# A change to a kernel

A Trainium2 kernel in raw Bass. Each change is traced through the code before it is run; then its result is given, and at the end why.

## The inputs

From the reference program:

~~~python
kernel_name = 'mk_adj_preln_d2_adj_r2_7977ea'
_drawn_inputs = setup_inputs
def setup_inputs(seed: int=0):
    np.random.seed(seed)
    _w = jnp.asarray
    def _rec_inputs():
        import jax
        import jax.numpy as jnp
        _gk = jax.random.key(seed)
        x = -0.0005207 + 1.001 * jax.random.normal(jax.random.fold_in(_gk, 1), (8192, 128), jnp.float32)
        _a = jax.random.bernoulli(jax.random.fold_in(_gk, 2), 0.000976562, (8192, 8192))
        adj = _a.astype(jnp.int32)
        return (x, adj)
    x, adj = _rec_inputs()
    def _L0_gnn_setup():
        import jax, jax.numpy as jnp
        import numpy as np
        N, D, H = (4096, 128, 128)
        KEEP_RATIO = 0.5
        TEMP = 1.0
        COS_EPS = 0.0001
        NEG = -9000000000000000.0
        def _cos_normalize(x):
            n = jnp.linalg.norm(x, axis=-1, keepdims=True)
            return x / jnp.maximum(n, COS_EPS)
        key = jax.random.key(seed)
        k1, k2, k3, k4 = jax.random.split(key, 4)
        features = jax.random.normal(k1, (N, D), dtype=jnp.float32)
        adj = jax.random.randint(k2, (N, N), 0, 2, dtype=jnp.int32)
        Wq = jax.random.normal(k3, (H, D), dtype=jnp.float32) * 0.001
        Wk = jax.random.normal(k4, (H, D), dtype=jnp.float32) * 0.001
        return {'features': features, 'adj': adj, 'Wq': Wq, 'Wk': Wk}
    _L0_gnn_all = _L0_gnn_setup()
    _L0_gnn_in = {k: v for k, v in _L0_gnn_all.items() if k in ('Wq', 'Wk')}
    del _L0_gnn_all
    def _L1_gnn_setup():
        import jax, jax.numpy as jnp
        import numpy as np
        N = 4096
        D_IN = 128
        D_OUT = 128
        NEG_INF = -9000000000000000.0
        key = jax.random.key(seed)
        k1, k2, k3, k4 = jax.random.split(key, 4)
        node_features = jax.random.normal(k1, (N, D_IN), dtype=jnp.float32)
        adjacency_matrix = jax.random.randint(k2, (N, N), 0, 2, dtype=jnp.int32)
        W = jax.random.normal(k3, (D_OUT, D_IN), dtype=jnp.float32) / np.sqrt(D_IN)
        b_W = jnp.zeros((D_OUT,), dtype=jnp.float32)
        a_vec = jax.random.normal(k4, (2 * D_OUT,), dtype=jnp.float32) / np.sqrt(2 * D_OUT)
        b_a = jnp.zeros((1,), dtype=jnp.float32)
        return {'node_features': node_features, 'adjacency_matrix': adjacency_matrix, 'W': W, 'b_W': b_W, 'a_vec': a_vec, 'b_a': b_a}
    _L1_gnn_all = _L1_gnn_setup()
    _L1_gnn_in = {k: v for k, v in _L1_gnn_all.items() if k in ('W', 'b_W', 'a_vec', 'b_a')}
    del _L1_gnn_all
    return {'x': x, 'adj': adj, 'L0_gnn_Wq': _L0_gnn_in['Wq'], 'L0_gnn_Wk': _L0_gnn_in['Wk'], 'L1_gnn_W': _L1_gnn_in['W'], 'L1_gnn_b_W': _L1_gnn_in['b_W'], 'L1_gnn_a_vec': _L1_gnn_in['a_vec'], 'L1_gnn_b_a': _L1_gnn_in['b_a']}
def setup_inputs(seed=0):
    import zlib
    import numpy as np
    out = dict(_drawn_inputs(seed))
    spreads = {'L1_gnn_b_W': (0.0, 0.1)}
    factors = {}
    for name, (base, spread) in spreads.items():
        noise = np.random.default_rng([zlib.crc32(name.encode()), seed]).standard_normal(out[name].shape)
        drawn = base * np.exp(spread * noise) if base else spread * noise
        out[name] = jnp.asarray(drawn.astype(out[name].dtype))
    for name, factor in factors.items():
        out[name] = (out[name] * factor).astype(out[name].dtype)
    return out
~~~

## The kernel

This version passes the check below. Parts that the changes do not touch are left out, as marked.

~~~python
import concourse.bass as bass
from concourse import mybir
from contextlib import ExitStack
class Chain:
    def __init__(self, eng, sem):
        self.eng, self.sem, self.at, self.n = eng, sem, 0, 0
    def __call__(self, instruction):
        self.n += 1
        instruction.then_inc(self.sem, 1)
        self.eng.wait_ge(self.sem, self.at + self.n)
    def add(self, instruction):
        self.n += 1
        instruction.then_inc(self.sem, 1)
        return self.n
    def wait(self, n):
        self.eng.wait_ge(self.sem, self.at + n)
    def loop(self, i, first, per):
        self.start, self.first, self.per = self.at + self.n, first, per
        self.at, self.n = self.start + (i - first) * per, 0
    def ended(self, end):
        assert self.n == self.per, (self.n, self.per)
        self.at, self.n = self.start + (end - self.first) * self.per, 0
def peel(eng, link, first, end, body):
    before = link.n if link else 0
# ... lines 25 to 32 left out
def adjacency_layers(nc, x, adj, wq, wk, w, b_w, a_vec, b_a, out):
    fp32, fp16, bf16, i32, fp8 = mybir.dt.float32, mybir.dt.float16, mybir.dt.bfloat16, mybir.dt.int32, mybir.dt.float8e4
    ALU, ACT, AX = mybir.AluOpType, mybir.ActivationFunctionType, mybir.AxisListType
    N, D = x.shape
    P = 128
# ... lines 38 to 49 left out
    S, K = 24, 5
    QT, C = 8, 27
    NQ = T // QT
    SPAN = ((0, 4), (2, 8), (5, 11), (8, 14), (12, 18), (15, 21), (18, 24), (21, 27))
    GIVEN = (range(0, 4), range(4, 8), range(8, 11), range(11, 14), range(14, 18), range(18, 21), range(21, 24), range(24, 27))
    SETS = ((range(0, 2), range(2, 4)), (range(4, 6), range(6, 8)), (range(8, 11),), (range(11, 14),),
            (range(14, 16), range(16, 18)), (range(18, 21),), (range(21, 24),), (range(24, 27),))
    MOST, WIDE = 4, 6 * P
# ... lines 58 to 62 left out
    ROW = D + 2
    CODE, ID, OFF, REC = D, D + S, D + S + 1, D + S + 2
    EPS, COS_EPS, LEAK, KEEP = 1e-5, 1e-4, 0.2, 0.5
# ... lines 66 to 73 left out
    tab0 = nc.dram_tensor("tab0", (N + 1, ROW), fp32).ap()
    tab1 = nc.dram_tensor("tab1", (N + 1, ROW), fp32).ap()
# ... lines 76 to 87 left out
    ctx = ExitStack()
    with ctx:
        def sb(name, shape, dt=fp32):
            return ctx.enter_context(nc.sbuf_tensor(name, shape, dt))
        def sem(name):
            return ctx.enter_context(nc.semaphore(name))
# ... lines 94 to 99 left out
        column, checks = sb("column", [P, 1]), sb("checks", [P, 3 + 2 * QT])
# ... lines 101 to 105 left out
        wa = sb("wa", [P, ROW])
# ... lines 107 to 117 left out
        A_W = RING * PIECE + T * REC + (GR * K + CR) * ROW + CR * REC
# ... lines 119 to 127 left out
        G = [take(K * ROW).rearrange("p (s c) -> p s c", s=K) for _ in range(GR)]
        Gc = take(CR * ROW).rearrange("p (s c) -> p s c", s=CR)
        Ec = take(CR * REC).rearrange("p (s c) -> p s c", s=CR)
        ring_i = [r.bitcast(i32) for r in ring]
        ring8 = [r.bitcast(fp8).rearrange("p (n b) -> p n b", b=4)[:, :, 0] for r in ring]
        pos[0] = g_at
        hst = [take(TB * ROW).rearrange("p (s c) -> p s c", s=TB) for _ in range(HR)]
        hT = [take(TB * D).rearrange("p (s c) -> p s c", s=TB) for _ in range(2)]
        assert pos[0] <= g_at + (GR * K + CR) * ROW
        prod = [sb(f"prod{p}", [P, SLOTS, D]) for p in range(2)]
        qksq = [prod[p][:, 0:2 * TB, :] for p in range(2)]
        wraw = prod[0][:, 0:3, :].rearrange("p s c -> p (s c)")
        diag = [sb(f"diag{p}", [P, K, D]) for p in range(DR)]
        brow = prod[0][0:1, 3:5, :].rearrange("p s c -> p (s c)")[:, 0:D + 1]
        Wc = sb("Wc", [P, 9, P])
        W = [[Wc[:, c, :] for c in range(6)],
             [*(Wc[:, c, :] for c in range(6, 9)), *(proj[:, c * D:(c + 1) * D] for c in range(3))]]
        meanb = Wc[:, 0, :]
        R = [sb(f"R{p}", [P, WIDE]) for p in range(2)]
        score = [sb(f"score{p}", [P, SLOTS]) for p in range(2)]
        weight = [sb(f"weight{p}", [P, SLOTS]) for p in range(4)]
        h2, hT2, tw = sb("h2", [P, 2, D]), sb("hT2", [P, 2 * D]), sb("tw", [P, 2, ROW])
        bst, mv = sb("bst", [P, TB, 6]), [sb(f"mv{p}", [P, TB, 2]) for p in range(8)]
        mv2 = [sb(f"mv2{p}", [P, 2, 2]) for p in range(2)]
        lnv, root0, newton, eps = sb("lnv", [P, 2]), sb("root0", [P, 2]), sb("newton", [P, 2]), sb("eps", [P, 1])
        eps_kept = sb("eps_kept", [P, 1])
        deviation, norm = [sb(f"deviation{p}", [P, TB]) for p in range(4)], [sb(f"norm{p}", [P, 2 * TB]) for p in range(2)]
        norm2, rnorm = [sb(f"norm2{p}", [P, 2 * TB]) for p in range(2)], [sb(f"rnorm{p}", [P, 2 * TB]) for p in range(4)]
        den = [sb(f"den{p}", [P, 1]) for p in range(2)]
        top = sb("top", [P, 2, 2, TOP])
        keys = sb("keys", [P, 2, HALF])
        edge_row = R[0][0:1, 0:2 * ROW].rearrange("p (a c) -> p a c", a=2)
        FLAT = 4 * TOP
        keyi, wi = sb("keyi", [P, FLAT], i32), sb("wi", [P, FLAT], i32)
        wpos = sb("wpos", [P, 2, 2 * TOP])
        left = [sb(f"left{r}", [P, FLAT])[:, :] for r in range(ROUNDS)]
        tbit = [sb(f"tbit{r}", [P, FLAT], i32) for r in range(ROUNDS - 1)]
        expo = [sb(f"expo{r}", [P, 2, 2 * TOP], i32) for r in range(ROUNDS - 1)]
        expo.append(keyi[:, :].rearrange("p (a s) -> p a s", a=2))
        cand = sb("cand", [P, 2, ROUNDS, 2 * TOP])
# ... lines 168 to 174 stand in the diff
        def spread(a, n):
            return a.unsqueeze(2).to_broadcast([P, a.shape[1], n])
        def repeat(a, n):
            return a.unsqueeze(1).to_broadcast([P, n, a.shape[1]])
        s_w, s_const, s_cpool, s_cdve = sem("weights_loaded"), sem("constants_made"), sem("pool_chain"), sem("const_chain")
        s_wt, s_edge, s_edged = sem("weights_multiplied"), sem("edge_rows_stored"), sem("edge_rows_made")
        s_asum, s_wcopied = sem("avec_summed"), sem("weights_copied")
        s_x = [sem(f"x_loaded_{b}") for b in range(8)]
        s_adj = [sem(f"adj_loaded_{r}") for r in range(RING)]
        s_piece = sem("piece_folded")
        def load_piece(sp, m):
            t, f = m // PIECES, m % PIECES
            sp.dma_start(ring_i[m % RING], adj_b[t // TB, t % TB, :, f * PIECE:(f + 1) * PIECE]).then_inc(s_adj[m % RING], 16)
        def loads_sync(sp):
            def load_x(b):
                sp.dma_start(res[:, 8 * b:8 * b + 8, :].rearrange("p (b s) c -> p b s c", s=TB),
                             x_b[:, 2 * b:2 * b + 2, :, :]).then_inc(s_x[b], 16)
            load_x(0)
            for k, m in enumerate((wq, wk, w)):
                sp.dma_start(wraw[:, k * D:(k + 1) * D], m).then_inc(s_w, 16)
            sp.dma_start(avec[:, 0:1], a_vec[D:2 * D].rearrange("(p o) -> p o", o=1)).then_inc(s_w, 16)
            sp.dma_start(avec[:, 1:2], a_vec[0:D].rearrange("(p o) -> p o", o=1)).then_inc(s_w, 16)
            sp.dma_start(bcol[:, :], b_w.rearrange("(p o) -> p o", o=1)).then_inc(s_w, 16)
            sp.dma_start(brow[:, 0:D], b_w.rearrange("(o p) -> o p", o=1)).then_inc(s_w, 16)
            sp.dma_start(brow[:, D:D + 1], b_a.rearrange("(o p) -> o p", o=1)).then_inc(s_w, 16)
            for b in range(1, 4):
                load_x(b)
            for m in range(RING):
                load_piece(sp, m)
            for b in range(4, 8):
                load_x(b)
            sp.wait_ge(s_edged, 1)
            for p, tab in enumerate((tab0, tab1)):
                sp.dma_start(tab[0:1, :], edge_row[:, p, :]).then_inc(s_edge, 16)
        def constants_gpsimd(pool):
            link = Chain(pool, s_cpool)
            link(nc.gpsimd.memset(ident[:, :], 0.0))
            nc.gpsimd.affine_select(out=ident[:, :], in_=ident[:, :], compare_op=ALU.not_equal,
                                    fill=1.0, base=0, pattern=[[-1, P]], channel_multiplier=1).then_inc(s_const, 1)
            nc.gpsimd.memset(column[:, :], 1.0).then_inc(s_const, 1)
# ... lines 215 to 233 left out
        def weights_tensor(pe):
            pe.wait_ge(s_const, 2)
            pe.wait_ge(s_w, 128)
            nc.tensor.transpose(ps[3][:, 0:D], wraw[:, 0:D], ident[:, :])
            nc.tensor.transpose(ps[3][:, D:2 * D], wraw[:, D:2 * D], ident[:, :])
            nc.tensor.matmul(ps[3][:, 2 * D:3 * D], wraw[:, D:2 * D], wraw[:, 0:D], start=True, stop=True).then_inc(s_wt, 1)
            nc.tensor.transpose(ps[7][:, 0:D], wraw[:, 2 * D:3 * D], ident[:, :])
            nc.tensor.matmul(ps[7][:, D:D + 2], wraw[:, 2 * D:3 * D], avec[:, :], start=True, stop=True)
            nc.tensor.matmul(ps[7][:, 2 * D:3 * D], column[0:1, 0:1].to_broadcast([1, P]), brow[0:1, 0:D], start=True, stop=True)
            pe.wait_ge(s_asum, 1)
            nc.tensor.matmul(ps[7][:, 3 * D:3 * D + 1], bcol[:, 0:1].to_broadcast([P, P]), asum[:, :], start=True, stop=False)
            nc.tensor.matmul(ps[7][:, 3 * D:3 * D + 1], column[0:1, 0:1].to_broadcast([1, P]), brow[0:1, D:D + 1], start=False,
                             stop=True).then_inc(s_wt, 1)
        def constants_vector(dve, link):
# ... lines 248 to 260 left out
            for b in range(BITS):
                nc.vector.tensor_scalar(fold[:, b, :], ident[:, :], float(1 << (POS + b + ONE8)), None,
                                        ALU.mult).then_inc(s_cdve, 1)
        MADE = 2 + HR + 2 + QT + BITS
        def weights_vector(dve):
# ... lines 266 to 268 left out
            nc.vector.tensor_scalar(proj[:, 0:2 * D], ps[3][:, 0:2 * D], 1.0 / KEEP, None, ALU.mult).then_inc(s_wcopied, 1)
            nc.vector.tensor_scalar(proj[:, 2 * D:3 * D], ps[3][:, 2 * D:3 * D], KEEP ** -2, None,
                                    ALU.mult).then_inc(s_wcopied, 1)
            dve.wait_ge(s_wt, 2)
            nc.vector.tensor_copy(wa[:, :], ps[7][:, 0:ROW]).then_inc(s_wcopied, 1)
            nc.vector.tensor_copy(bias[:, :], ps[7][:, 2 * D:3 * D]).then_inc(s_wcopied, 1)
            nc.vector.tensor_copy(c0[:, :], ps[7][:, 3 * D:3 * D + 1]).then_inc(s_wcopied, 1)
        COPIED = 5
        class Second:
# ... lines 278 to 298 left out
            def vector_stats(self, dve, link, i):
                dve.wait_ge(self.root, 2 * i + 2)
                link(nc.vector.tensor_tensor(newton[:, :], root0[:, :], root0[:, :], ALU.mult))
                link(nc.vector.scalar_tensor_tensor(out=newton[:, :], in0=mv2[i % 2][:, :, 1], scalar=EPS, in1=newton[:, :],
                                                    op0=ALU.add, op1=ALU.mult))
                link(nc.vector.tensor_scalar(newton[:, :], newton[:, :], -0.5, 1.5, ALU.mult, ALU.add))
                two = slice(2 * i, 2 * i + 2)
                link(nc.vector.tensor_tensor(rstd_all[:, two], newton[:, :], root0[:, :], ALU.mult))
                nc.vector.scalar_tensor_tensor(out=nb_all[:, two], in0=mv2[i % 2][:, :, 0], scalar=-1.0, in1=rstd_all[:, two],
                                               op0=ALU.mult, op1=ALU.mult).then_inc(self.stats, 1)
# ... lines 309 to 330 left out
            def tensor_pr(self, pe, i):
                pe.wait_ge(self.hT, i + 1)
                for p in range(2):
                    last = nc.tensor.matmul(second_ps[:, p * 256:p * 256 + ROW], hT2[:, p * D:(p + 1) * D], wa[:, :],
                                            start=True, stop=True)
                last.then_inc(self.pr, 1)
            def scalar_rows(self, act, i):
                act.wait_ge(self.pr, i + 1)
                if i >= 1:
                    act.wait_ge(self.stored, 16 * i)
                got_ps = second_ps.rearrange("p (s c) -> p s c", s=2)
                nc.scalar.activation(tw[:, :, 0:D + 1], got_ps[:, :, 0:D + 1], ACT.Copy).then_inc(self.rows, 1)
                nc.scalar.activation(s1_all[:, 2 * i:2 * i + 2], got_ps[:, :, D + 1], ACT.Identity,
                                     bias=c0[:, :]).then_inc(self.rows, 1)
                act.wait_ge(self.rows, 2 * i + 2)
                act.dma_start(self.rows_at(tab1, 2 * i, 2), tw[:, :, :]).then_inc(self.stored, 16)
            def all_stored(self, eng):
                eng.wait_ge(self.stored, 16 * PAIRS)
        s_var, s_dev, s_n2, s_nrm = sem("t0_variances"), sem("t0_deviations"), sem("t0_norms2"), sem("t0_norms")
        s_ln, s_h, s_tr, s_hT = sem("t0_stats"), sem("t0_h"), sem("t0_transposed"), sem("t0_hT")
        s_qk, s_k, s_sq, s_rows, s_kp = sem("t0_qk"), sem("t0_k"), sem("t0_squares"), sem("t0_rows"), sem("t0_keys")
        s_tst, s_kc, s_res0 = [sem(f"t0_stored_{p}") for p in range(HR)], sem("t0_keys_copied"), sem("t0_residuals")
        s_free, s_n, s_off = sem("keys_free"), sem("spill_counts"), sem("spill_offsets")
        s_took = sem("spill_offsets_taken")
        s_R, s_E, s_Eev, s_idx = sem("owner_mask"), sem("owner_rows"), sem("owner_rows_copied"), sem("shared_idx_written")
        s_own, s_last = sem("own_idx_written"), sem("last_own_gathered")
        s_g = [[sem(f"{tag}_gathered_{q}") for q in range(GR)] for tag in ("own", "spill")]
        s_prod, s_red, s_ex = sem("l0_products"), sem("l0_scores"), sem("l0_weights")
        s_dg, s_W, s_pv, s_fin = sem("l0_diag"), sem("l0_spill_weights"), sem("l0_weighted"), sem("l0_finished")
        s_ch0, s_flagT, s_flag, s_miss = sem("l0_chain"), sem("flag_transposed"), sem("flag_set"), sem("flag_columns")
        second = Second("second", block_rows_of)
        pos[0] = 0
        R1 = [take(WIDE) for _ in range(4)]
        mask = [take(WIDE // 2).bitcast(bf16) for _ in range(MASKS1)]
        sc = [take(K + WIDE) for _ in range(2)]
        WT = [take(WIDE).rearrange("p (s c) -> p s c", c=P) for _ in range(2)]
        outb = [take(D) for _ in range(4)]
        assert pos[0] <= RING * PIECE
        pos[0] = g_at
        GO = [take(K * ROW).rearrange("p (s c) -> p s c", s=K) for _ in range(GR1)]
        GS = take(CR1 * ROW).rearrange("p (s c) -> p s c", s=CR1)
        rest = [h2[:, p, :] for p in range(2)]
# ... lines 373 to 381 stand in the diff
        s_go = [*s_g[0], *s_g[1][0:GR1 - GR]]
        go_before = [16 * K * len(range(q, T, GR)) for q in range(GR)]
        go_before[(T - 1) % GR] -= 16 * (K - 3)
        go_before += [16 * sum(len(GIVEN[t % QT]) for t in range(q, T, GR)) for q in range(GR)]
        s_gs = [sem(f"l1_spill_gathered_{u}") for u in range(QT)]
        s_T, s_sc, s_ex1, s_tr1 = sem("l1_edge_scores"), sem("l1_scores"), sem("l1_exp"), sem("l1_weights_transposed")
        s_WT, s_dg1, s_pv1, s_rows1 = sem("l1_spill_weights"), sem("l1_diag"), sem("l1_weighted"), sem("l1_rows")
        s_out = [sem(f"l1_stored_{q}") for q in range(4)]
        def span(t):
            first, end = SPAN[t % QT]
            return first, end - first
        def runs(t):
            g, n = C * (t // QT) + GIVEN[t % QT][0], len(GIVEN[t % QT])
            a = min(n, CR - g % CR)
            return [(0, a, g % CR)] + ([(a, n, 0)] if a < n else [])
        def shared(t, c):
            v = t if c in GIVEN[t % QT] else t - 1
            return v, K + c - GIVEN[v % QT][0], (C * (t // QT) + c) % CR
        def paired(t):
            return sum(PAIRED) * (t // QT) + sum(PAIRED[0:t % QT])
        def sets(t):
            return sum(map(len, SETS)) * (t // QT) + sum(map(len, SETS[0:t % QT]))
        def made(t):
            return 2 * t + sum(len(runs(v)) for v in range(t))
        def red(t):
            return K * t + C * (t // QT) + GIVEN[t % QT][0]
        def spilled(t):
            return 16 * sum(len(GIVEN[v % QT]) for v in range(t % GR, t + 1, GR))
# ... lines 410 to 416 stand in the diff
            e, n = (C * (t // QT) + GIVEN[t % QT][0]) % CR1, len(GIVEN[t % QT])
            a = min(n, CR1 - e)
            return [(0, a, e)] + ([(a, n, 0)] if a < n else [])
        def spreads(t):
            return sum(len(on_ring(v)) for v in range(t))
        def masks1_scalar(act, t):
            first, n = span(t)
            r, m = R1[t % 4][:, 0:n * P], mask[t % MASKS1][:, 0:n * P]
            if t >= MASKS1:
                act.wait_ge(s_taken, taken(t - MASKS1 + 1))
            nc.scalar.activation(r, iota[:, 0:n * P], ACT.Abs, bias=middle[:, t:t + 1]).then_inc(s_R1, 1)
            act.wait_ge(s_R1, 2 * t + 1)
            nc.scalar.activation(m, r, ACT.Relu, bias=reach[:, t:t + 1], scale=OUT).then_inc(s_R1, 1)
        def lists_sync(sp):
            for t in range(T):
                sp.wait_ge(s_rows1, t + 1)
                sp.dma_start(out_b[t // TB, t % TB], outb[t % 4]).then_inc(s_out[t % 4], 16)
            for q in range(4):
                sp.wait_ge(s_out[q], 16 * (T // 4))
        def lists_gpsimd(pool):
            second.all_stored(pool)
            for t in range(T):
                (h, u), q = divmod(t, QT), t % GR1
                if t >= GR1:
                    pool.wait_ge(s_pv1, t - GR1 + 1)
                for c in GIVEN[u]:
                    pool.indirect_dma_start(
                        out=GS[:, (C * h + c) % CR1, :], out_offset=None, in_=tab1,
                        in_offset=bass.IndirectOffsetOnAxis(ap=idx_shared[:, h, c:c + 1], axis=0),
                        bounds_check=None).then_inc(s_gs[u], 16)
                for s in range(K):
                    pool.indirect_dma_start(
                        out=GO[q][:, s, :], out_offset=None, in_=tab1,
                        in_offset=bass.IndirectOffsetOnAxis(ap=idx_own[:, t, s:s + 1], axis=0),
                        bounds_check=None).then_inc(s_go[q], 16)
        def lists_tensor(pe):
            pe.wait_ge(s_hm, 1)
            nc.tensor.matmul(mean_ps[:, 0:D], hmean[:, 0:1].to_broadcast([P, P]), wa[:, 0:D], start=True,
# ... lines 455 to 464 stand in the diff
                p, (first, n) = t % 2, span(t)
                pe.wait_ge(s_ex1, t + 1)
                if t >= 1:
                    pe.wait_ge(s_WT, 2 * t)
                for c in range(n):
                    last = nc.tensor.transpose(WT_ps[c // 4][:, c % 4 * P:(c % 4 + 1) * P],
                                               sc[p][:, K + c * P:K + (c + 1) * P], ident[:, :])
                last.then_inc(s_tr1, 1)
            def weighted(t):
                p, q, h, (first, n) = t % 2, t % GR1, t // QT, span(t)
                pe.wait_ge(s_dg1, t + 1)
                pe.wait_ge(s_WT, 2 * t + 2)
                if t >= 2:
                    pe.wait_ge(s_rows1, t - 1)
                for s in range(K + n):
                    lhs = diag[p][:, s, :] if s < K else WT[p][:, s - K, :]
                    rhs = GO[q][:, s, :] if s < K else GS[:, (C * h + first + s - K) % CR1, :]
                    last = nc.tensor.matmul(out_ps[p][:, 0:ROW], lhs, rhs, start=s == 0, stop=s == K + n - 1)
                last.then_inc(s_pv1, 1)
            edge_scores(0)
            edge_scores(1)
            for t in range(T):
                transposes(t)
                if t + 2 < T:
                    edge_scores(t + 2)
                weighted(t)
        def lists_scalar(act):
            def copy_weights(t):
                p, (first, n) = t % 2, span(t)
                act.wait_ge(s_tr1, t + 1)
                if t >= 2:
                    act.wait_ge(s_pv1, t - 1)
                for b in range(2):
                    m = min(n - 4 * b, 4)
                    if m > 0:
                        last = nc.scalar.copy(WT[p][:, 4 * b:4 * b + m, :],
                                              WT_ps[b][:, 0:m * P].rearrange("p (s c) -> p s c", s=m))
                        last.then_inc(s_WT, 1 if n > 4 else 2)
            def own_weights(t):
                p, (first, n) = t % 2, span(t)
                act.wait_ge(s_sc, t + 1)
                nc.scalar.activation(sc[p][:, 0:K + n * P], sc[p][:, 0:K + n * P], ACT.Exp,
# ... lines 507 to 510 left out
                for s in range(K):
                    last = nc.scalar.activation(diag[p][:, s, :], ident[:, :], ACT.Copy, scale=sc[p][:, s:s + 1])
                last.then_inc(s_dg1, 1)
# ... lines 514 to 516 left out
                if t >= 1:
                    copy_weights(t - 1)
                if t < T:
                    own_weights(t)
                if t + AT1 < T:
                    masks1_scalar(act, t + AT1)
        def lists_vector(dve):
            link = Chain(dve, s_ch1)
            def spread_scores(t):
                h, u = divmod(t, QT)
                dve.wait_ge(s_gs[u], 16 * len(GIVEN[u]) * (h + 1))
                for a, b, e in on_ring(t):
                    nc.vector.tensor_tensor(on_diag[t % 2][:, a:b, :], repeat(ident[:, :], b - a),
                                            spread(GS[:, e:e + b - a, D], P), ALU.mult).then_inc(s_spread, 1)
            def finish(t):
                p = t % 2
                link(nc.vector.scalar_tensor_tensor(out=rest[p], in0=meanb[:, :], scalar=none_all[:, t:t + 1],
                                                    in1=res[:, t, :], op0=ALU.mult, op1=ALU.add))
                link.add(nc.vector.tensor_tensor(rest[p], rest[p], bias[:, :], ALU.add))
                dve.wait_ge(s_pv1, t + 1)
                d = share[:, p:p + 1]
                link(nc.vector.tensor_scalar(d, out_ps[p][:, ONE:ONE + 1], none_all[:, t:t + 1], None, ALU.add))
                link(nc.vector.reciprocal(d, d))
                link(nc.vector.tensor_tensor(d, d, some_all[:, t:t + 1], ALU.mult))
                if t >= 4:
                    dve.wait_ge(s_out[t % 4], 16 * (t // 4))
                nc.vector.scalar_tensor_tensor(out=outb[t % 4], in0=out_ps[p][:, 0:D], scalar=d, in1=rest[p],
                                               op0=ALU.mult, op1=ALU.add).then_inc(s_rows1, 1)
            dve.wait_ge(second.hT, PAIRS)
            nc.vector.tensor_reduce(hmean[:, :], hsum[:, :], AX.X, ALU.add).then_inc(s_hm, 1)
            dve.wait_ge(s_mean, 1)
            link(nc.vector.tensor_scalar(meanb[:, :], mean_ps[:, 0:D], 1.0 / N, None, ALU.mult))
            spread_scores(0)
            spread_scores(1)
            for t in range(T):
                p, q, (first, n) = t % 2, t % GR1, span(t)
                s1 = s1_all[:, t:t + 1]
# ... lines 554 to 573 stand in the diff
                    finish(t - 2)
                if t + 2 < T:
                    spread_scores(t + 2)
            finish(T - 2)
            finish(T - 1)
        pos[0] = 0
        wide = take(N)
        e_d = take(N)
        adj_d = e_d.bitcast(i32)
        e_t = e_d.rearrange("p (t c) -> p t c", t=T)
        feat = take(T * ROW).rearrange("p (t c) -> p t c", t=T)
        e_c, pT = [take(512) for _ in range(2)], [take(512) for _ in range(2)]
        kT, own_d, out_d = take(D), take(D), take(D)
        CH = N // 512
        NL = 8
        class Dense:
            def __init__(self, tag, over):
                self.over = over
                self.feat, self.row = sem(f"{tag}_feat"), sem(f"{tag}_row")
                self.wide_ps, self.wide, self.adj = sem(f"{tag}_wide_ps"), sem(f"{tag}_wide"), sem(f"{tag}_adj")
                if over:
                    self.stored = sem(f"{tag}_stored")
                else:
                    self.x, self.own, self.kept = sem(f"{tag}_x"), sem(f"{tag}_own"), sem(f"{tag}_keys_kept")
                    self.k_ps, self.kT = sem(f"{tag}_k_ps"), sem(f"{tag}_kT")
                self.scores, self.exp, self.masked = sem(f"{tag}_scores"), sem(f"{tag}_exp"), sem(f"{tag}_masked")
                self.blocks, self.blocks_sb, self.summed = sem(f"{tag}_blocks"), sem(f"{tag}_blocks_sb"), sem(f"{tag}_summed")
                self.rows, self.chain = sem(f"{tag}_rows"), sem(f"{tag}_chain")
            def sync(self, sp):
                tab = tab1 if self.over else tab0
                if not self.over:
                    for b in range(NB):
                        sp.dma_start(kp_tab[b * TB * P:(b + 1) * TB * P, :].rearrange("(p s) c -> p s c", s=TB),
                                     owner[:, b * TB:(b + 1) * TB, 0:D]).then_inc(self.kept, 16)
                    sp.wait_ge(self.kept, 16 * NB)
                    for b in range(NL):
                        sp.dma_start(res[:, b * 8:(b + 1) * 8, :], x_t[:, b * 8:(b + 1) * 8, :]).then_inc(self.x, 16)
# ... lines 611 to 617 left out
                def tile(t, first):
# ... lines 619 to 624 left out
                    else:
                        sp.dma_start(own_d, kp_t[bass.ds(t, 1)].rearrange("o p c -> (o p) c")).then_inc(self.own, 16)
# ... lines 627 to 630 left out
            def tensor(self, pe):
                pe.wait_ge(self.row, 16 if self.over else NL)
                for c in range(CH):
                    if c >= 2:
                        pe.wait_ge(self.wide, c - 1)
                    if self.over:
                        last = nc.tensor.matmul(ps[c % 2], column[0:1, 0:1].to_broadcast([1, P]), e_d[0:1, c * 512:(c + 1) * 512], start=True, stop=True)
                    else:
                        for s in range(4):
                            last = nc.tensor.transpose(ps[c % 2][:, s * P:(s + 1) * P], e_t[:, 4 * c + s, :], ident[:, :])
# ... lines 641 to 643 left out
                def tile(t, first):
                    if not self.over:
                        pe.wait_ge(self.own, 16 * (t + 1))
                        nc.tensor.transpose(ps[7][:, 0:P], own_d, ident[:, :]).then_inc(self.k_ps, 1)
                        pe.wait_ge(self.kT, t + 1)
                        for c in range(CH):
                            if not first or c >= 4:
                                pe.wait_ge(self.exp, CH * t + c - 3)
                            nc.tensor.matmul(ps[c % 4], kT, wide[:, c * 512:(c + 1) * 512], start=True,
# ... lines 653 to 655 left out
                    def add_up(c):
                        pe.wait_ge(self.blocks_sb, CH * t + c + 1)
                        for s in range(4):
                            last = nc.tensor.matmul(ps[6][:, 0:D], pT[c % 2][:, s * P:(s + 1) * P], feat[:, 4 * c + s, 0:D],
                                                    start=c == 0 and s == 0, stop=c == CH - 1 and s == 3)
                        last.then_inc(self.summed, 1)
                    for c in range(CH):
                        pe.wait_ge(self.masked, t + 1 if self.over else CH * t + c + 1)
                        for s in range(4):
                            a = c * 512 + s * P
                            last = nc.tensor.transpose(ps[4 + c % 2][:, s * P:(s + 1) * P], e_d[:, a:a + P], ident[:, :])
# ... lines 667 to 672 left out
            def scalar(self, act):
                def tile(t, first):
# ... lines 675 to 677 left out
                    else:
                        for c in range(CH):
# ... lines 680 to 682 left out
                            nc.scalar.activation(e_c[c % 2], ps[c % 4], ACT.Exp).then_inc(self.exp, 1)
                    for c in range(CH):
# ... lines 685 to 687 left out
                        nc.scalar.copy(pT[c % 2], ps[4 + c % 2]).then_inc(self.blocks_sb, 1)
                peel(act, None, 0, T, tile)
                act.wait_ge(self.rows, T)
            def vector(self, dve):
                link = Chain(dve, self.chain)
                if not self.over:
                    dve.wait_ge(self.feat, 16 * NL)
                    for b in range(NL):
                        eight = slice(8 * b, 8 * b + 8)
                        nc.vector.tensor_tensor(e_t[:, eight, :], feat[:, eight, 0:D], spread(feat[:, eight, RN], D),
                                                ALU.mult).then_inc(self.row, 1)
                for c in range(CH):
                    dve.wait_ge(self.wide_ps, c + 1)
                    nc.vector.tensor_copy(wide[:, c * 512:(c + 1) * 512], ps[c % 2]).then_inc(self.wide, 1)
# ... lines 702 to 707 left out
                def first_layer(t, first):
                    dve.wait_ge(self.k_ps, t + 1)
                    nc.vector.tensor_copy(kT, ps[7][:, 0:P]).then_inc(self.kT, 1)
                    dve.wait_ge(self.adj, 16 * (t + 1))
                    for c in range(CH):
                        cols = slice(c * 512, (c + 1) * 512)
                        dve.wait_ge(self.exp, CH * t + c + 1)
                        nc.vector.tensor_tensor(e_d[:, cols], e_c[c % 2], adj_d[:, cols], ALU.mult).then_inc(self.masked, 1)
# ... lines 716 to 720 left out
                    link(nc.vector.tensor_scalar(keep, none, (1.0 - KEEP) / KEEP, 1.0, ALU.mult, ALU.add))
                    link(nc.vector.scalar_tensor_tensor(out=row(res, t), in0=row(feat, t), scalar=keep, in1=row(res, t),
                                                        op0=ALU.mult, op1=ALU.add))
                    dve.wait_ge(self.summed, CH * t + CH)
                    nc.vector.scalar_tensor_tensor(out=row(res, t), in0=ps[6][:, 0:D], scalar=den_d, in1=row(res, t),
                                                   op0=ALU.mult, op1=ALU.add).then_inc(self.rows, 1)
                def second_layer(t, first):
                    s1 = s1_all[:, bass.ds(t, 1)]
                    dve.wait_ge(self.adj, 16 * (t + 1))
                    link(nc.vector.tensor_scalar(e_d, adj_d, -1.0, DENSE_FAR, ALU.add, ALU.mult))
                    link(nc.vector.tensor_tensor(e_d, e_d, wide, ALU.add))
                    link(nc.vector.tensor_scalar(e_d, e_d, s1, None, ALU.add))
                    link(nc.vector.scalar_tensor_tensor(out=e_d, in0=e_d, scalar=LEAK, in1=e_d, op0=ALU.mult, op1=ALU.max))
                    link(nc.vector.tensor_reduce(top_s, e_d, AX.X, ALU.max))
                    nc.vector.tensor_scalar(far, top_s, -1.0, None, ALU.mult).then_inc(self.scores, 1)
# ... lines 736 to 741 left out
                    nc.vector.scalar_tensor_tensor(out=out_d, in0=ps[6][:, 0:D], scalar=den_d, in1=row(res, t),
                                                   op0=ALU.mult, op1=ALU.add).then_inc(self.rows, 1)
# ... lines 744 to 796 left out
        assert all(t <= 2 * i - 2 for at in (placed, placed_soon) for t, i in at.items())
        with nc.Block() as block:
# ... lines 799 to 807 left out
            def _(pool):
                def residuals(b):
# ... lines 810 to 813 left out
                    nc.gpsimd.tensor_tensor(owner[:, four, 0:D], owner[:, four, 0:D], spread(rk, D), ALU.mult).then_inc(s_kp, 1)
# ... lines 815 to 829 left out
                def gather_shared(t):
                    pool.wait_ge(s_idx, t + 1)
                    for c in GIVEN[t % QT]:
# ... lines 833 to 847 left out
            def _(pe):
                def transposes(b):
# ... lines 850 to 852 left out
                    for s in range(TB):
                        last = nc.tensor.transpose(ps[2 + 4 * (b % 2)][:, s * D:(s + 1) * D], hst[b % HR][:, s, 0:D],
                                                   ident[:, :])
                    last.then_inc(s_tr, 1)
                def project(b):
# ... lines 858 to 860 left out
                    for f in range(2):
                        if b >= 1:
                            pe.wait_ge(s_sq, 2 * (b - 1) + f + 1)
                        for s in range(2):
                            last = nc.tensor.matmul(ps[4 + f][:, s * 256:(s + 1) * 256], hT[b % 2][:, 2 * f + s, :],
# ... lines 866 to 869 left out
                    for s in range(TB):
                        last = nc.tensor.matmul(ps[3 + 4 * (b % 2)][:, s * D:(s + 1) * D], hT[b % 2][:, s, :],
# ... lines 872 to 886 left out
                def offsets(to, i):
# ... lines 888 to 890 left out
                    nc.tensor.matmul(to, column[:, 0:1].to_broadcast([P, P]), spilled_to[:, q, u:u + 2],
                                     start=False, stop=True).then_inc(s_off, 1)
                def owners(t):
# ... lines 894 to 896 left out
                    for g, chunks in enumerate(SETS[t % QT], sets(t)):
                        if g >= 2:
                            pe.wait_ge(s_Eev, g - 1)
                        for k, c in enumerate(chunks):
                            of = [w for w in (t, t + 1) if w <= v and c in range(*SPAN[w % QT])]
                            for w in of:
                                at = c - SPAN[w % QT][0]
                                last = nc.tensor.matmul(E_ps[g % 2][:, k * REC:(k + 1) * REC], R[w % 2][:, at * P:(at + 1) * P],
                                                        owner[:, w, :], start=w == of[0], stop=w == of[-1])
                        last.then_inc(s_E, 1)
                def weighted(t):
# ... lines 908 to 912 left out
                    for j in range(n):
                        v, s, e = shared(t, SPAN[t % QT][0] + j)
                        nc.tensor.matmul(pv_ps[p][:, 0:ROW], W[p][j], Gc[:, e, :], start=j == 0, stop=False)
                    for s in range(K):
                        last = nc.tensor.matmul(pv_ps[p][:, 0:ROW], diag[t % DR][:, s, :], G[q][:, s, :], start=False,
                                                stop=s == K - 1)
                    last.then_inc(s_pv, 1)
                def weighted_last(t):
# ... lines 921 to 923 left out
                    for j in range(n):
                        v, s, e = shared(t, SPAN[t % QT][0] + j)
                        nc.tensor.matmul(pv_ps[p][:, 0:ROW], W[p][j], Gc[:, e, :], start=j == 0, stop=False)
                    for part, (a, b) in enumerate(((0, 3), (3, K))):
                        pe.wait_ge(s_dg, t + 1 + part)
                        for s in range(a, b):
                            last = nc.tensor.matmul(pv_ps[p][:, 0:ROW], diag[t % DR][:, s, :], G[q][:, s, :], start=False,
# ... lines 931 to 989 left out
            def _(act):
# ... lines 991 to 1000 left out
                def copy_hT(b):
# ... lines 1002 to 1004 left out
                    nc.scalar.copy(hT[b % 2], ps[2 + 4 * (b % 2)].rearrange("p (s c) -> p s c", s=TB)).then_inc(s_hT, 1)
                def squares(b):
                    for f in range(2):
# ... lines 1008 to 1010 left out
                        nc.scalar.activation(qksq[b % 2][:, 4 * f:4 * f + 4, :],
                                             ps[4 + f].rearrange("p (s c) -> p s c", s=4), ACT.Square).then_inc(s_sq, 1)
                def copy_keys(b):
                    act.wait_ge(s_k, b + 1)
                    nc.scalar.copy(owner[:, TB * b:TB * b + TB, 0:D],
                                   ps[3 + 4 * (b % 2)].rearrange("p (s c) -> p s c", s=TB)).then_inc(s_kc, 1)
# ... lines 1017 to 1030 left out
                def copy_owners(t):
                    if t >= GR:
                        act.wait_ge(s_W, paired(t - GR + 1))
                    for g, chunks in enumerate(SETS[t % QT], sets(t)):
# ... lines 1035 to 1042 left out
                def scores(t, first, end):
                    p, q = t % 2, t % GR
                    for s in range(first, end):
                        if s in (0, 3):
                            act.wait_ge(s_prod, made(t) + 1 + s // 3)
                        if s >= K:
                            for k, (a, b, e) in enumerate(runs(t)):
# ... lines 1050 to 1058 left out
                def slots(t):
                    return K + len(GIVEN[t % QT])
# ... lines 1061 to 1130 left out
                def last_scores(t, first, end, n):
                    act.wait_ge(s_prod, made(t) + n)
                    for s in range(first, end):
                        if s < K:
                            norm_of = G[t % GR][:, s, RN:RN + 1]
                        else:
                            norm_of = Gc[:, shared(t, GIVEN[t % QT][s - K])[2], RN:RN + 1]
# ... lines 1138 to 1179 left out
            def _(dve):
# ... lines 1181 to 1193 left out
                def stats(b):
# ... lines 1195 to 1197 left out
                    nc.vector.scalar_tensor_tensor(out=nb_all[:, four], in0=mv[b % 8][:, :, 0], scalar=-1.0,
                                                   in1=rstd_all[:, four], op0=ALU.mult, op1=ALU.mult).then_inc(s_ln, 1)
# ... lines 1200 to 1229 left out
                def decode(i):
# ... lines 1231 to 1238 left out
                    for r in range(ROUNDS):
# ... lines 1240 to 1250 left out
                        link.add(nc.vector.scalar_tensor_tensor(out=cand[:, :, r, :], in0=expo[r][:, :, :],
                                                                scalar=float(WORDS), in1=wpos[:, :, :],
                                                                op0=ALU.mult, op1=ALU.add))
# ... lines 1254 to 1257 left out
                def compact(i):
# ... lines 1259 to 1274 left out
                    link(nc.vector.scalar_tensor_tensor(out=own_fix[:, :], in0=owner[:, two, CODE], scalar=0.0,
                                                        in1=own_code[:, two], op0=ALU.is_le, op1=ALU.mult))
# ... lines 1277 to 1289 left out
                    link.add(nc.vector.tensor_scalar(reach[:, two], of, -0.5 * OUT, 0.5 * OUT, ALU.mult, ALU.add))
                    link.add(nc.vector.scalar_tensor_tensor(out=middle[:, two], in0=of, scalar=-0.5, in1=shift[:, u:u + 2],
                                                            op0=ALU.mult, op1=ALU.add))
# ... lines 1293 to 1297 left out
                def select(t):
                    h = t // QT
                    dve.wait_ge(s_Eev, sets(t + 1))
                    for a, b, e in runs(t):
                        c, f = GIVEN[t % QT][0] + a, e + b - a
                        link.add(nc.vector.tensor_tensor(sel[:, a:b], edge_at[:, c:c + b - a], Ec[:, e:f, OFF], ALU.subtract))
                    n = len(GIVEN[t % QT])
                    link.wait(link.n)
                    link(nc.vector.tensor_tensor(hit[:, 0:n, :], repeat(slot_at[:, :], n), spread(sel[:, 0:n], S), ALU.is_equal))
                    for a, b, e in runs(t):
                        link.add(nc.vector.tensor_tensor(hit[:, a:b, :], hit[:, a:b, :], Ec[:, e:e + b - a, CODE:CODE + S],
                                                         ALU.mult))
                    link.wait(link.n)
                    c = GIVEN[t % QT][0]
                    nc.vector.tensor_reduce(idx_shared[:, h, c:c + n], hit[:, 0:n, :], AX.X, ALU.max).then_inc(s_idx, 1)
                def own_products(t):
# ... lines 1314 to 1320 left out
                    for a, b in ((0, 3), (3, K)):
                        nc.vector.tensor_tensor(prod[p][:, a:b, :], G[q][:, a:b, 0:D], repeat(owner[:, t, 0:D], b - a),
                                                ALU.mult).then_inc(s_prod, 1)
                def spill_products(t):
                    p, q = t % 2, t % GR
                    dve.wait_ge(s_g[1][q], spilled(t))
                    for a, b, e in runs(t):
                        nc.vector.tensor_tensor(prod[p][:, K + a:K + b, :], Gc[:, e:e + b - a, 0:D], Ec[:, e:e + b - a, 0:D],
                                                ALU.mult).then_inc(s_prod, 1)
                def spill_weights(t):
# ... lines 1331 to 1334 left out
                    for j in range(PAIRED[t % QT]):
                        v, s, e = shared(t, SPAN[t % QT][0] + j)
                        nc.vector.tensor_scalar(W[p][j], iota[:, p * P:(p + 1) * P], Ec[:, e, ID:ID + 1],
                                                weight[v % 4][:, s:s + 1], ALU.is_equal, ALU.mult).then_inc(s_W, 1)
                def finish(t):
# ... lines 1340 to 1342 left out
                    nc.vector.scalar_tensor_tensor(out=res[:, t, :], in0=pv_ps[p][:, 0:D], scalar=den[p][:, :],
                                                   in1=res[:, t, :], op0=ALU.mult, op1=ALU.add).then_inc(s_fin, 1)
# ... lines 1345 to 1375 left out
                for t in range(-1, T):
# ... lines 1377 to 1388 left out
                    for at in (placed, placed_soon):
                        if t in at:
                            offsets(off_ps[:, 0:2], at[t])
# ... lines 1392 to 1404 left out
                    if t == T - 2:
# ... lines 1406 to 1420 left out
                        for c, bound in enumerate((float(HALF) - 1, 0.0, 0.0)):
# ... lines 1422 to 1425 left out
                def last_own_products(t, first, end, landed, n):
                    dve.wait_ge(landed, n)
                    nc.vector.tensor_tensor(prod[t % 2][:, first:end, :], G[t % GR][:, first:end, 0:D],
                                            repeat(owner[:, t, 0:D], end - first), ALU.mult).then_inc(s_prod, 1)
# ... lines 1430 to 1450 left out
def kernel(**inputs):
# ... lines 1452 to 1461 left out
    for i, (shape, dtype) in enumerate(_OUTS):
# ... lines 1463 to 1467 left out
~~~

## The check

Each version is built for the chip and then run in the instruction-level simulator with its race detector on. The run must end, and the outputs must be finite and agree with the reference within bounds. A version can fail by a data race, a semaphore race, a deadlock, NaN or inf, wrong values, a read of memory that it has not written, or a refusal by the build. The simulator fills memory that was never written with NaN and refuses most reads of bytes that still belong to an earlier tile. The race detector takes semaphore waits and drains, with what follows from them, as order. Queue order serves between TensorE's matmuls and transposes, except in the row-tile case below; on another engine it does not order a compute instruction's write after an earlier compute instruction's read, whatever the distance. It also counts as data races, when nothing orders them, two engines on one PSUM bank and 32-partition quadrant, reads included; two matmuls from different row tiles of one tiling mode into one bank and quadrant; and two Pool instructions in which different Q7 cores both read or both write the same 16 partitions, the cores being counted from each operand's start partition. A wait on an engine's compute instruction covers its earlier compute instructions. Most reads of SBUF or PSUM bytes last written under another tensor's name are refused, padding included.

## Change 1, to the kernel above

~~~diff
--- before.py
+++ after.py
@@ -168,7 +168,9 @@
         got = sb("got", [P, 2, S])
         own_fix = sb("own_fix", [P, 2])
         sel, hit = sb("sel", [P, MOST]), sb("hit", [P, MOST, S])
-        ps = [ctx.enter_context(nc.psum_tensor(f"ps{i}", [P, 512], fp32))[:, :] for i in range(8)]
+        ps = [ctx.enter_context(nc.psum_tensor(f"ps{i}", [P, 512], fp32))[:, :] for i in range(6)]
+        ps_wide = ctx.enter_context(nc.psum_tensor("ps_wide", [P, 1024], fp32))[:, :]
+        ps += [ps_wide[:, 0:512], ps_wide[:, 512:1024]]
         keys_ps = ps[0:2]
         pv_ps, E_ps, second_ps, off_ps = ps[2:4], ps[4:6], ps[6], ps[7]
         off0_ps = ps[2]
@@ -373,9 +375,10 @@
         ends = cand[:, :, :, :].rearrange("p a r s -> p (a r s)")[:, 0:T].rearrange("p (q u) -> p q u", u=QT)
         assert pos[0] - g_at <= (GR * K + CR) * ROW + CR * REC
         negm, share = sb("negm", [P, 2]), sb("share", [P, 2])
-        T_ps, WT_ps, out_ps = (ps[0], ps[1], ps[6], ps[7]), ps[2:4], ps[4:6]
+        T_ps, WT_ps, raw_ps = (ps[0], ps[1], ps[5]), ps[2:4], ps_wide
+        out_ps = [ps[4][:, 0:ROW], ps[4][:, ROW:2 * ROW]]
         on_diag = [prod[p][:, 0:MOST, :] for p in range(2)]
-        mean_ps = ps[5]
+        mean_ps = ps[4][:, 2 * ROW:2 * ROW + D]
         s_taken, s_spread = sem("l1_edge_scores_taken"), sem("l1_edge_scores_on_diagonals")
         s_hm, s_mean, s_ch1 = sem("mean_h"), sem("mean_row"), sem("l1_chain")
         s_R1 = sem("l1_owner_mask")
@@ -410,7 +413,7 @@
         def window(t):
             (first, n), g = span(t), GIVEN[t % QT]
             tail = g[0] - first
-            return ([(0, tail, (t - 1) % 4, first - GIVEN[(t - 1) % QT][0])] if tail else []) + [(tail, n, t % 4, 0)]
+            return ([(0, tail, (t - 1) % 3, first - GIVEN[(t - 1) % QT][0])] if tail else []) + [(tail, n, t % 3, 0)]
         def taken(t):
             return sum(len(window(v)) for v in range(t))
         def on_ring(t):
@@ -455,10 +458,10 @@
                              stop=True).then_inc(s_mean, 1)
             def edge_scores(t):
                 n = len(GIVEN[t % QT])
-                if t >= 4:
-                    pe.wait_ge(s_taken, taken(t - 2))
+                if t >= 3:
+                    pe.wait_ge(s_taken, taken(t - 1))
                 pe.wait_ge(s_spread, spreads(t + 1))
-                last = nc.tensor.matmul(T_ps[t % 4][:, 0:n * P], column[:, 0:1].to_broadcast([P, P]),
+                last = nc.tensor.matmul(T_ps[t % 3][:, 0:n * P], column[:, 0:1].to_broadcast([P, P]),
                                         on_diag[t % 2][:, 0:n, :], start=True, stop=True)
                 last.then_inc(s_T, 1)
             def transposes(t):
@@ -554,20 +557,20 @@
                 m = mask[t % MASKS1]
                 dve.wait_ge(s_T, t + 1)
                 dve.wait_ge(s_R1, 2 * t + 2)
-                if t >= 2:
-                    dve.wait_ge(s_tr1, t - 1)
-                    dve.wait_ge(s_dg1, t - 1)
                 link.wait(link.n)
                 for a, b, bank, at in window(t):
-                    nc.vector.scalar_tensor_tensor(out=sc[p][:, K + a * P:K + b * P], in0=T_ps[bank][:, at * P:(at + b - a) * P],
+                    nc.vector.scalar_tensor_tensor(out=raw_ps[:, K + a * P:K + b * P], in0=T_ps[bank][:, at * P:(at + b - a) * P],
                                                    scalar=s1, in1=m[:, a * P:b * P], op0=ALU.add,
                                                    op1=ALU.subtract).then_inc(s_taken, 1)
                 dve.wait_ge(s_taken, taken(t + 1))
                 dve.wait_ge(s_go[q], go_before[q] + 16 * K * (t // GR1 + 1))
-                link(nc.vector.tensor_scalar(sc[p][:, 0:K], GO[q][:, 0:K, D], s1, None, ALU.add))
-                whole = sc[p][:, 0:K + n * P]
-                link(nc.vector.scalar_tensor_tensor(out=whole, in0=whole, scalar=LEAK, in1=whole, op0=ALU.mult,
-                                                    op1=ALU.max))
+                link(nc.vector.tensor_scalar(raw_ps[:, 0:K], GO[q][:, 0:K, D], s1, None, ALU.add))
+                raw, whole = raw_ps[:, 0:K + n * P], sc[p][:, 0:K + n * P]
+                if t >= 2:
+                    dve.wait_ge(s_tr1, t - 1)
+                    dve.wait_ge(s_dg1, t - 1)
+                link(nc.vector.tensor_scalar(whole, raw, LEAK, None, ALU.mult))
+                link(nc.vector.tensor_tensor(whole, raw, whole, ALU.max))
                 link(nc.vector.tensor_reduce(negm[:, p:p + 1], whole, AX.X, ALU.max))
                 nc.vector.tensor_scalar(negm[:, p:p + 1], negm[:, p:p + 1], -1.0, None, ALU.mult).then_inc(s_sc, 1)
                 if t >= 2:
~~~

### Trace

1. The hunks, in order.
   - PSUM allocation: `ps0` to `ps5` stay, one 1024-column tensor `ps_wide` replaces banks 6 and 7, and `ps[6]`, `ps[7]` become its halves.
   - Layer-two PSUM map: `T_ps` goes from four banks to three (0, 1, 5). `raw_ps` is `ps_wide`. Both `out_ps` buffers and `mean_ps` move into `ps[4]`.
   - `window`: bank index mod 3.
   - `edge_scores`: wait from t = 3, on `taken(t - 1)`, bank `t % 3`.
   - `lists_vector`: raw scores go to `raw_ps`, the waits on `s_tr1`/`s_dg1` move later, and the leaky step becomes two instructions.

2. Allocation. Six tensors of 2048 bytes plus one of 4096 make 16384 bytes per partition, all of PSUM. The halves of `ps_wide` are 512 fp32 each, so each still lies in one bank if the tensors are placed in order from bank 0. Matmuls into `ps[6]` and `ps[7]` carry the name `ps_wide` throughout. This closes.

3. Columns in `ps[4]`. `ROW` is 130, so the buffers are 0:130 and 130:260, and `mean_ps` is 260:388, all under 512. The three are disjoint.
   Can a `start=True` matmul clear another open group? The groups on the PE are whole loops: the mean, then `weighted(0)`, then `weighted(1)`. None is interleaved with another in bank 4, and clearing touches bits, not data. Numbers stay right.

4. `mean_ps`: could `weighted(0)` write bank 4 while VectorE reads the mean? `link(nc.vector.tensor_scalar(meanb...` waits for its completion before the loop. `weighted(0)` waits `s_dg1` 1, which ScalarE gives after `s_sc` 1, given by VectorE after `meanb`. Ordered.

5. `T_ps` with three banks. `edge_scores(3)` writes bank index 0, last holding trip 0. Its readers are `window(0)` and the tail part of `window(1)`. The wait is `taken(2)`, which counts windows 0 and 1. For t=10, index 1, previous owner 7, readers `window(7)` and `window(8)`, wait `taken(9)` counting through 8. Correct.
   Within `window(t)`, indices t%3 and (t-1)%3 differ. Edge tile t+1 goes to the third bank, and tile t+2, which reuses (t-1)%3, waits for `taken(t+1)`. No collision on these banks.

6. Does the tighter wait deadlock? PE trip t issues `transposes(t)`, then `edge_scores(t + 2)` needing `taken(t+1)` and `spreads(t+3)`, then `weighted(t)`. The VectorE trip t takes window t, then does `finish(t - 2)` needing `s_pv1` t-1, from `weighted(t-2)`, then `spread_scores(t + 2)`. `weighted(t-2)` precedes PE trip t, so every wait points to earlier work. At t=0, `edge_scores(2)` has no taken wait and needs only the spread that VectorE makes in its trip 0. No cycle appears.

7. `raw_ps` legality. The widest span is K + 6·128 = 773 fp32, under 1024, crossing a bank boundary on VectorE output; the one-bank rule of the Trainium skill concerns a matmul output. Each VectorE instruction has one PSUM tensor input: the windows read `T_ps` with `m` in SBUF, and `tensor_tensor(whole, raw, whole, ALU.max)` has raw in PSUM and whole in SBUF. Outputs are fp32. The `[P,K]` column comes from `GO` in SBUF.
   `raw_ps` 0:K is written by the first `link`, and K onward by the windows, which together cover K + n·P. Every read follows its write, with the `s_taken` wait and links between.

8. Who last used `ps_wide` before `raw_ps`? `second_ps` is read by ScalarE in `scalar_rows`. Could that read overlap the first window write? The windows run after `s_T` 1, whose edge tile needs spread scores, which wait `s_gs` for gathers issued after `second.all_stored(pool)`. The stores are issued after the `rows` waits. Ordered. `off_ps` in `ps[7]` has its reads in left-out lines; VectorE's queue with its chain is not fully visible, so no finding is drawn there.

9. The moved waits. `sc[p]` is still read by ScalarE `own_weights(t-2)` and PE `transposes(t-2)`. Its first write is now `tensor_scalar(whole, raw, ...)`, and the waits `s_tr1` t-1 and `s_dg1` t-1 stand directly before it. The arithmetic max(raw, 0.2·raw) equals the old form. `raw_ps` of trip t+1 overwrites bytes whose last read was linked. Closed.

10. `out_ps` in one bank: can VectorE read half p while TensorE writes half 1-p? Before the change the halves were banks 4 and 5. Now `finish(0)` reads `out_ps[0]` after `s_pv1` ≥ 1, in VectorE trip 2. `weighted(1)` writes `out_ps[1]`, columns 130:260 of the same bank and all quadrants.
    - `weighted(1)` waits `s_dg1` 2, `s_WT` 4, and no `s_rows1`, since t < 2. `s_dg1` 2 and `s_WT` 4 need only the scores of VectorE trip 1.
    - Before it on the PE, `edge_scores(3)` waits `taken(2)` and `spreads(4)`: windows through 1, and `spread_scores(3)`, made at the end of VectorE trip 1. `finish(0)` is in trip 2, after all of these. So `weighted(1)` need not follow `finish(0)`.

11. The other direction: must `finish(0)` follow `weighted(1)`? VectorE trip 2 waits `s_T` 3 (`edge_scores(2)`, PE trip 0), `s_R1` 6 from ScalarE masks, `s_tr1` 1, `s_dg1` 1 and `s_go` for trip 2. The `s_go` gathers wait at most `s_pv1` t-GR1+1, and GR1 exceeds GR because `s_g[1][0:GR1 - GR]` supplies additional gather semaphores beyond `s_g[0]`; with GR1 at least 2 that is `weighted(0)` at latest. A mask wait through `s_taken` is VectorE's own. None covers `weighted(1)`.

12. A middle trip, t=20: `weighted(20)` waits `s_rows1` 19, so `finish(18)` is done. `finish(19)` sits in VectorE trip 21, needs `s_pv1` 20 only, and reads bank 4 columns 130:260 while `weighted(20)` writes 0:130. At the end, `finish(T-2)` and `weighted(T-1)` stand the same way. Nothing orders the pair. The Trainium skill states that TensorE writing and VectorE reading one bank and quadrant collide even at disjoint columns, and the check counts that as a data race.

13. Weighing. Addresses, values, space and waits on `T_ps`, `sc` and `raw_ps` hold. The unordered pair `finish(t-1)` against `weighted(t)` on bank 4 recurs from t=1 on nearly every trip. The column split prevents wrong overlap of bytes but not the bank conflict. The forecast is a data race through a PSUM bank conflict, met as soon as layer two reaches `weighted(1)` and `finish(0)`.

Verdict before the run: it fails with a data race (chance of passing: 4 in 100).

### Result

The version failed with a data race.

~~~text
PsumBankConflict: PSUM bank conflict (core 0): DVE READ(ps4) and the earlier PE WRITE(ps4) both use PSUM bank 4, partitions 0-31, and nothing orders them: the earlier instruction is PE instruction #2572 and engine DVE is only synchronized with PE instructions through #2554.
Prior Instruction I-9110 :  PE Matmult out=[dt.float32@ps4_set+130:[[512, 128], [1, 130]]] in=[dt.float32@arena_set+27604:[[31074, 128], [1, 130]], dt.float32@arena_set+9866:[[31074, 128], [1, 128]]] start_tensor_calc=False stop_tensor_calc=True tile_size=(128, 128) tile_position=(0, 0)  update:S[l1_weighted]++1
Current Instruction I-22371 : DVE TensorScalarPtr wait:S[l1_weighted]>=1 out=[dt.float32@share_set:[[2, 128], [1, 1]]] in=[dt.float32@ps4_set+129:[[512, 128], [1, 1]], dt.float32@none_all_set:[[64, 128], [1, 1]]] op0=AluOpType.add reverse0=False op1=AluOpType.bypass reverse1=False apply_transpose=False is_tensor_scalar_addr=False is_scalar_tensor_tensor=False is_tensor_tensor_scan=False negate_second_output=False  update:S[l1_chain]++1
~~~

## Trying a fix

Step 10 found it. DVE's `finish(0)`, wait `l1_weighted` >= 1, reads `ps4` column 129, synchronized through PE #2554, the end of `weighted(0)`. Six transposes, one edge matmul and eleven weighted matmuls later, #2572 closes `weighted(1)` at `ps4` column 130. `weighted(t)` needs `finish(t - 1)` finished.

~~~diff
--- before.py
+++ after.py
@@ -478,6 +478,6 @@
                 pe.wait_ge(s_dg1, t + 1)
                 pe.wait_ge(s_WT, 2 * t + 2)
-                if t >= 2:
-                    pe.wait_ge(s_rows1, t - 1)
+                if t >= 1:
+                    pe.wait_ge(s_rows1, t)
                 for s in range(K + n):
                     lhs = diag[p][:, s, :] if s < K else WT[p][:, s - K, :]
~~~

`s_rows1` at t marks `finish(t - 1)` complete, so bank 4 alternates strictly between the engines. The new risk is a deadlock. `finish(t - 1)` needs `s_pv1` t, edge tile t+1 and the scores of trip t+1, none from `weighted(t)`. The `s_gs` gathers for t+2 already had to precede `weighted(t)`. The tail closes with `finish(T - 2)`. A hidden fault in banks 5 to 7, whose earlier uses are partly left out, is the remaining doubt. Chance of passing: 88 in 100.

The patched version passed the check.

The run confirms that with `s_rows1` at t the check finds no conflict or deadlock; the patched version was not run on a chip. The patch cures the fault, since `finish(t - 1)` and `weighted(t)` are now ordered. It keeps the whole change but gives up their possible overlap, so the second half of `out_ps` no longer lets them run together. No other printed pair needs mending. The moved waits and the three-bank ring were not tested alone.

## Why change 1 failed

The deciding rule is that bank and quadrant count, not columns. It stands in the check, and the Trainium skill's PSUM page says the same: a TensorE write and a VectorE read in one bank and quadrant collide even at disjoint columns, giving wrong reads and status 1004. Before the change `ps[4:6]` kept the two in different banks, and `s_rows1` at t - 1 guarded reuse of one bank. A chip whose accesses overlap in time would be harmed.

The trace in hindsight. The forecast was right. Steps 10 and 11 decided it, naming the exact pair.

Step 5 is false in "readers `window(7)` and `window(8)`": for t=8, t % QT is 0 and the tail is 0, so only `window(7)` reads tile 7; the wait still suffices.

Step 12 is false in "needs `s_pv1` 20 only": `finish(19)` also waits `s_out[3]` for 64, which does not order `weighted(20)`.

Step 8 left `off_ps` open on left-out lines, and step 11's reason that GR1 exceeds GR does not follow, since the slice `s_g[1][0:GR1 - GR]` is empty when the two are equal; the value of GR1 stands in left-out lines, and the step needs only that it is at least 2. The patched version keeps `raw_ps` over both halves of `ps_wide` and the three-bank `edge_scores` wait. Its pass supports the conclusions of steps 5 to 9, and shows no conflict on banks 6 and 7.

To carry over. When a change packs two PSUM buffers into one bank, check that each access to one, read or write, is ordered with every access of another engine to the other in the same quadrant, since disjoint columns of one bank and quadrant still collide.
